# Rescheduling of the cross-moment reduction and strip summation on the vector engine in the window-attention phase

A Trainium2 kernel in raw Bass, reviewed for correctness before it was run.

## The reference

~~~python
import numpy as np
import jax
import jax.numpy as jnp
def _softmax(x, axis=-1):
    return jax.nn.softmax(x, axis=axis)
def _gelu(x):
    return jax.nn.gelu(x, approximate=True)
def _silu(x):
    return jax.nn.silu(x)
def _sigmoid(x):
    return jax.nn.sigmoid(x)
def _layernorm(x, axis=-1, eps=1e-5):
    m = jnp.mean(x, axis=axis, keepdims=True)
    v = jnp.var(x, axis=axis, keepdims=True)
    return (x - m) / jnp.sqrt(v + eps)
def _scatter_add(tgt, idx, src, axis=0):
    return tgt.at[idx].add(src)
def _segment_sum(src, seg, n):
    return jax.ops.segment_sum(src, seg, n)
kernel_name = 'mk_conv_preact_d2_conv_nchw96_cb91d3'
def setup_inputs(seed: int = 0):
    np.random.seed(seed)
    _w = jnp.asarray
    def _rec_inputs():
        import jax
        import jax.numpy as jnp
        _gk = jax.random.key(seed)
        x = -4.65e-05 + 0.9999 * jax.random.normal(jax.random.fold_in(_gk, 1), (8, 96, 256, 256), jnp.float32)
        return x
    x = _rec_inputs()
    def _L0_conv_setup():
        import jax, jax.numpy as jnp
        import numpy as np
        WS = 16
        NH = 8
        EPS = 1e-06
        BN_EPS = 1e-05
        def _l2norm(t):
            return t / jnp.linalg.norm(t, axis=-2, keepdims=True)
        key = jax.random.key(seed)
        k1, k2, k3 = jax.random.split(key, 3)
        B, C, H, W = (8, 96, 256, 256)
        x = jax.random.normal(k1, (B, C, H, W), dtype=jnp.float32)
        w_qkv = jax.random.normal(k2, (3 * C, C), dtype=jnp.float32) * (1.0 / np.sqrt(C))
        w_proj = jax.random.normal(k3, (C, C), dtype=jnp.float32) * (1.0 / np.sqrt(C))
        gamma = jnp.ones((C,), dtype=jnp.float32)
        beta = jnp.zeros((C,), dtype=jnp.float32)
        return {'x': x, 'w_qkv': w_qkv, 'w_proj': w_proj, 'gamma': gamma, 'beta': beta}
    _L0_conv_all = _L0_conv_setup()
    _L0_conv_in = {k: v for k, v in _L0_conv_all.items() if k in ('w_qkv', 'w_proj', 'gamma', 'beta', )}
    del _L0_conv_all
    def _L1_conv_setup():
        import jax, jax.numpy as jnp
        import numpy as np
        WT_LEVELS = 3
        def haar2d(x):
            a = x[:, :, 0::2, 0::2]
            b = x[:, :, 0::2, 1::2]
            c = x[:, :, 1::2, 0::2]
            d = x[:, :, 1::2, 1::2]
            ll = (a + b + c + d) * 0.5
            lh = (a - b + c - d) * 0.5
            hl = (a + b - c - d) * 0.5
            hh = (a - b - c + d) * 0.5
            return jnp.stack([ll, lh, hl, hh], axis=2)
        def ihaar2d(co):
            ll, lh, hl, hh = (co[:, :, 0], co[:, :, 1], co[:, :, 2], co[:, :, 3])
            a = (ll + lh + hl + hh) * 0.5
            b = (ll - lh + hl - hh) * 0.5
            c = (ll + lh - hl - hh) * 0.5
            d = (ll - lh - hl + hh) * 0.5
            B, C, h, w = ll.shape
            top = jnp.stack([a, b], axis=-1).reshape(B, C, h, 2 * w)
            bot = jnp.stack([c, d], axis=-1).reshape(B, C, h, 2 * w)
            return jnp.stack([top, bot], axis=3).reshape(B, C, 2 * h, 2 * w)
        def dwconv(x, w):
            return jax.lax.conv_general_dilated(x, w, (1, 1), 'SAME', dimension_numbers=('NCHW', 'OIHW', 'NCHW'), feature_group_count=x.shape[1])
        key = jax.random.key(seed)
        ks = jax.random.split(key, 5)
        B, C, H, W, K, L = (8, 96, 224, 224, 5, WT_LEVELS)
        x = jax.random.normal(ks[0], (B, C, H, W), jnp.float32)
        base_w = jax.random.normal(ks[1], (C, 1, K, K), jnp.float32) * 0.1
        base_b = jax.random.normal(ks[2], (C,), jnp.float32) * 0.01
        base_scale = jnp.ones((1, C, 1, 1), jnp.float32)
        wconv_w = jax.random.normal(ks[3], (L, 4 * C, 1, K, K), jnp.float32) * 0.1
        wscale = jnp.full((L, 1, 4 * C, 1, 1), 0.1, jnp.float32)
        return {'x': x, 'base_w': base_w, 'base_b': base_b, 'base_scale': base_scale, 'wconv_w': wconv_w, 'wscale': wscale}
    _L1_conv_all = _L1_conv_setup()
    _L1_conv_in = {k: v for k, v in _L1_conv_all.items() if k in ('base_w', 'base_b', 'base_scale', 'wconv_w', 'wscale', )}
    del _L1_conv_all
    return {
        "x": x,
        "L0_conv_w_qkv": _L0_conv_in["w_qkv"],
        "L0_conv_w_proj": _L0_conv_in["w_proj"],
        "L0_conv_gamma": _L0_conv_in["gamma"],
        "L0_conv_beta": _L0_conv_in["beta"],
        "L1_conv_base_w": _L1_conv_in["base_w"],
        "L1_conv_base_b": _L1_conv_in["base_b"],
        "L1_conv_base_scale": _L1_conv_in["base_scale"],
        "L1_conv_wconv_w": _L1_conv_in["wconv_w"],
        "L1_conv_wscale": _L1_conv_in["wscale"],
    }
def reference(x, L0_conv_w_qkv, L0_conv_w_proj, L0_conv_gamma, L0_conv_beta, L1_conv_base_w, L1_conv_base_b, L1_conv_base_scale, L1_conv_wconv_w, L1_conv_wscale):
    import jax
    import jax.numpy as jnp
    def _L0_conv_ref(x, w_qkv, w_proj, gamma, beta):
        import jax, jax.numpy as jnp
        import numpy as np
        WS = 16
        NH = 8
        EPS = 1e-06
        BN_EPS = 1e-05
        def _l2norm(t):
            return t / jnp.linalg.norm(t, axis=-2, keepdims=True)
        B, C, H, W = x.shape
        ws, nh = (WS, NH)
        d = C // nh
        Hp = (H + ws - 1) // ws * ws
        Wp = (W + ws - 1) // ws * ws
        if (Hp, Wp) != (H, W):
            x = jnp.pad(x, ((0, 0), (0, 0), (0, Hp - H), (0, Wp - W)))
        hh, ww = (Hp // ws, Wp // ws)
        qkv = jnp.einsum('oc,bchw->bohw', w_qkv, x)
        qkv = qkv.reshape(B, 3, nh, d, hh, ws, ww, ws)
        qkv = qkv.transpose(1, 0, 4, 6, 2, 3, 5, 7).reshape(3, B * hh * ww, nh, d, ws * ws)
        q, k, v = (qkv[0], qkv[1], qkv[2])
        q = _l2norm(q).transpose(0, 1, 3, 2)
        k = _l2norm(k)
        ksum = k.sum(axis=-1) + EPS
        tailor = 1.0 / (ws * ws + jnp.einsum('bhnc,bhc->bhn', q, ksum))
        kv = jnp.einsum('bhmn,bhcn->bhmc', k, v)
        attn = jnp.einsum('bhnm,bhmc->bhcn', q, kv)
        attn = attn + v.sum(axis=-1, keepdims=True)
        attn = attn * tailor[:, :, None, :]
        out = attn.reshape(B, hh, ww, nh, d, ws, ws)
        out = out.transpose(0, 3, 4, 1, 5, 2, 6).reshape(B, C, Hp, Wp)
        out = out[:, :, :H, :W]
        y = jnp.einsum('oc,bchw->bohw', w_proj, out)
        mean = y.mean(axis=(0, 2, 3), keepdims=True)
        var = y.var(axis=(0, 2, 3), keepdims=True)
        y = (y - mean) * jax.lax.rsqrt(var + BN_EPS)
        y = y * gamma[None, :, None, None] + beta[None, :, None, None]
        return y
    def _L1_conv_ref(x, base_w, base_b, base_scale, wconv_w, wscale):
        import jax, jax.numpy as jnp
        import numpy as np
        WT_LEVELS = 3
        def haar2d(x):
            a = x[:, :, 0::2, 0::2]
            b = x[:, :, 0::2, 1::2]
            c = x[:, :, 1::2, 0::2]
            d = x[:, :, 1::2, 1::2]
            ll = (a + b + c + d) * 0.5
            lh = (a - b + c - d) * 0.5
            hl = (a + b - c - d) * 0.5
            hh = (a - b - c + d) * 0.5
            return jnp.stack([ll, lh, hl, hh], axis=2)
        def ihaar2d(co):
            ll, lh, hl, hh = (co[:, :, 0], co[:, :, 1], co[:, :, 2], co[:, :, 3])
            a = (ll + lh + hl + hh) * 0.5
            b = (ll - lh + hl - hh) * 0.5
            c = (ll + lh - hl - hh) * 0.5
            d = (ll - lh - hl + hh) * 0.5
            B, C, h, w = ll.shape
            top = jnp.stack([a, b], axis=-1).reshape(B, C, h, 2 * w)
            bot = jnp.stack([c, d], axis=-1).reshape(B, C, h, 2 * w)
            return jnp.stack([top, bot], axis=3).reshape(B, C, 2 * h, 2 * w)
        def dwconv(x, w):
            return jax.lax.conv_general_dilated(x, w, (1, 1), 'SAME', dimension_numbers=('NCHW', 'OIHW', 'NCHW'), feature_group_count=x.shape[1])
        B, C, H, W = x.shape
        cur = x
        level_coeffs = []
        for i in range(WT_LEVELS):
            co = haar2d(cur)
            cur = co[:, :, 0]
            h, w = co.shape[-2:]
            flat = co.reshape(B, C * 4, h, w)
            flat = dwconv(flat, wconv_w[i]) * wscale[i]
            level_coeffs.append(flat.reshape(B, C, 4, h, w))
        next_ll = jnp.zeros_like(level_coeffs[-1][:, :, 0])
        for i in reversed(range(WT_LEVELS)):
            co = level_coeffs[i].at[:, :, 0].add(next_ll)
            next_ll = ihaar2d(co)
        base = dwconv(x, base_w) * base_scale + base_b.reshape(1, C, 1, 1)
        return base + next_ll
    def _gn(v, G=32, eps=1e-5):
        B_, C_, H_, W_ = v.shape
        g = v.reshape(B_, G, C_ // G, H_, W_)
        m = jnp.mean(g, axis=(2, 3, 4), keepdims=True)
        s = jnp.var(g, axis=(2, 3, 4), keepdims=True)
        return ((g - m) / jnp.sqrt(s + eps)).reshape(v.shape)
    def _ln_c(v, eps=1e-6):
        m = jnp.mean(v, axis=1, keepdims=True)
        s = jnp.var(v, axis=1, keepdims=True)
        return (v - m) / jnp.sqrt(s + eps)
    def _ln_t(v, eps=1e-5):
        m = jnp.mean(v, axis=-1, keepdims=True)
        s = jnp.var(v, axis=-1, keepdims=True)
        return (v - m) / jnp.sqrt(s + eps)
    def _to_tokens(v):
        B_, C_, H_, W_ = v.shape
        return v.reshape(B_, C_, H_ * W_).transpose(0, 2, 1)
    def _from_tokens(t, like):
        B_, C_, H_, W_ = like.shape
        return t.transpose(0, 2, 1).reshape(B_, C_, H_, W_)
    x = x + _L0_conv_ref(_gn(x), L0_conv_w_qkv, L0_conv_w_proj, L0_conv_gamma, L0_conv_beta)
    x = x + _L1_conv_ref(_gn(x), L1_conv_base_w, L1_conv_base_b, L1_conv_base_scale, L1_conv_wconv_w, L1_conv_wscale)
    return x
_drawn_inputs = setup_inputs
def setup_inputs(seed=0):
    import zlib
    import numpy as np
    out = dict(_drawn_inputs(seed))
    spreads = {'L0_conv_gamma': (1.0, 0.2),
     'L0_conv_beta': (0.0, 0.1),
     'L1_conv_base_scale': (1.0, 0.2),
     'L1_conv_wscale': (0.10000000149011612, 0.6)}
    factors = {'L1_conv_base_b': 8.0}
    for name, (base, spread) in spreads.items():
        noise = np.random.default_rng([zlib.crc32(name.encode()), seed]).standard_normal(out[name].shape)
        drawn = base * np.exp(spread * noise) if base else spread * noise
        out[name] = jnp.asarray(drawn.astype(out[name].dtype))
    for name, factor in factors.items():
        out[name] = (out[name] * factor).astype(out[name].dtype)
    return out
~~~

## The kernel before

This version passed the check below.

Parts that the change does not touch are left out, as marked.

~~~python
from contextlib import ExitStack
import concourse.bass as bass
from concourse import mybir
F32 = mybir.dt.float32
F32R = mybir.dt.float32r
ALU = mybir.AluOpType
ACT = mybir.ActivationFunctionType
AX = mybir.AxisListType
B, C, H, W = 8, 96, 256, 256
WS, NH = 16, 8
HD = C // NH
GROUPS = 32
ROWS_STRIP = WS
STRIPS_IMG = H // ROWS_STRIP
STRIPS = B * STRIPS_IMG
STRIP = ROWS_STRIP * W
PAIRS = W // WS // 2
WIN = WS * WS
TOK = 2 * WIN
TG = TOK // 128
LAST = STRIPS * PAIRS
STAT = 6
GN_EPS, BN_EPS, K_EPS = 1e-5, 1e-5, 1e-6
TAPS = 5
HALF = W // 2
WROWS = 64
HALO = 4
OROWS = 52
WINDOWS = -(-H // OROWS)
PAIRW = -(-WINDOWS // 2)
IMGS = 4
SETS = B // IMGS
ZW = HALF + 4
# ... lines 34 to 37 left out
NPAR = 2 + 2 * B
# ... lines 39 to 42 left out
def wt_attention_kernel(nc, x, wqkv_t, wp_t, gamma, beta, base_w, base_b, base_scale, wconv, wscale,
                        ident, gmean, head96, head8, keps, down, up, inside, out):
    y_dram = nc.dram_tensor("y_scratch", [B, C, H, W], F32, kind="Internal").ap()
    vec1 = nc.dram_tensor("vec1", [C, NV1 * V1], F32, kind="Internal").ap()
    vec2 = nc.dram_tensor("vec2", [C, NV2 * V2], F32, kind="Internal").ap()
    vec3 = nc.dram_tensor("vec3", [C, NV2 * V2], F32, kind="Internal").ap()
    par_dram = nc.dram_tensor("params", [C, NPAR], F32, kind="Internal").ap()
    x_strips = x.rearrange("b c (s r) w -> b s c (r w)", r=ROWS_STRIP)
    y_strips = y_dram.rearrange("b c (s r) w -> b s c (r w)", r=ROWS_STRIP)
    with ExitStack() as ctx:
        def sb(name, shape):
            return ctx.enter_context(nc.sbuf_tensor(name, shape, F32))
        def sem(name):
            return ctx.enter_context(nc.semaphore(name))
# ... lines 57 to 65 left out
        with ExitStack() as ph:
            xs = ph.enter_context(nc.sbuf_tensor("xs0", [C, 2, STRIP], F32))
            stat_x = ph.enter_context(nc.sbuf_tensor("stat_x", [C, B, 128 * STAT], F32))
            pads = ph.enter_context(nc.sbuf_tensor("pads", [C, NV1 * V1 + 2 * NV2 * V2], F32))
# ... lines 70 to 72 left out
            def ps_(name, shape):
                return ph.enter_context(nc.psum_tensor(name, shape, F32))
            def sem_(name):
                return ph.enter_context(nc.semaphore(name))
            def sb_(name, shape):
                return ph.enter_context(nc.sbuf_tensor(name, shape, F32))
# ... lines 79 to 231 left out
        stat_y = until_params.enter_context(nc.sbuf_tensor("stat_y", [C, LAST * STAT], F32))
        with ExitStack() as ph:
            xs = ph.enter_context(nc.sbuf_tensor("xs1", [C, 2, STRIP], F32))
            ys = ph.enter_context(nc.sbuf_tensor("ys", [C, 2, STRIP], F32))
            def ps_(name, shape):
                return ph.enter_context(nc.psum_tensor(name, shape, F32))
            def sem_(name):
                return ph.enter_context(nc.semaphore(name))
            def sb_(name, shape):
                return ph.enter_context(nc.sbuf_tensor(name, shape, F32))
            QR = C + NH
            wqkv_sb = sb_("wqkv_sb", [C, 3 * C])
            wqkv_hi, wqkv_lo = (ph.enter_context(nc.sbuf_tensor(n, [C, 3 * C], F32R)) for n in ("wqkv_hi", "wqkv_lo"))
            xn_hi, xn_lo = (ph.enter_context(nc.sbuf_tensor(n, [C, 2, TOK], F32R)) for n in ("xn_hi", "xn_lo"))
# ... lines 246 to 272 left out
            GW = C + 1
# ... lines 274 to 289 left out
            y_ready, y_copied, y_counted, xy_counted = (sem_(n) for n in ("y_ready", "y_copied", "y_counted", "xy_counted"))
            xy_summed = sem_("xy_summed")
            y_placed, pool_turn, pe_turn, act_turn = (sem_(n) for n in ("y_placed", "pool_turn", "pe_turn", "act_turn"))
            block = ph.enter_context(nc.Block())
# ... lines 294 to 318 left out
            def _(act):
# ... lines 320 to 327 left out
                def copy_y(n, j, first=False):
                    u = n * PAIRS + j
                    if not first:
                        act.wait_ge(xy_counted, u - 1)
                        act.wait_ge(y_placed, u - 1)
# ... lines 333 to 336 left out
                def step(n, k, j, first=False, last=False, load_no=None):
                    u = n * PAIRS + j
                    if not (first and j < 2):
                        copy_rb(u - 2)
                    act.wait_ge(kv_ready, u + 1)
                    s_.activation(ksq[:].rearrange("p (g c) -> p g c", g=TG), ps_kv[:, :, 0:C], ACT.Square
                                  ).then_inc(ksq_ready, 1)
                    s_.activation(v_sb[:, :, 0:C], ps_kv[:, :, C:2 * C], ACT.Copy).then_inc(v_copied, 1)
                    if not (first and j < 1):
                        copy_den(u - 1, (j - 1) % 2)
                    act.wait_ge(kss_ready, u + 1)
# ... lines 348 to 350 left out
                    s_.activation(qsq[:], ps_q[:], ACT.Square).then_inc(qsq_ready, 1)
                    if not (first and j < 2):
                        nn, _, jj = back(n, k, j, 2)
                        copy_y(nn, jj, first and j < 4)
                    if not (first and j < 1):
                        spread(u - 1)
                    if j + 3 == PAIRS and not last:
                        act.wait_ge(x_in[1 - k], load_no)
                    act.wait_ge(qss_ready, u + 1)
                    s_.activation(q_sb[C:QR, j % 2, :], ps_qn[C:QR, :], ACT.Sqrt).then_inc(qn_ready, 1)
                    if j + 3 < PAIRS:
                        normalise(n, k, j + 3)
                    elif not last:
                        normalise(n + 1, 1 - k, j + 3 - PAIRS)
                def copy_den(u, slot):
# ... lines 366 to 378 left out
                for j in range(3):
                    normalise(0, 0, j)
                for k in range(2):
                    for j in range(PAIRS):
                        step(k, k, j, first=k == 0, load_no=16 * (k + 1))
                with act.Fori(1, STRIPS // 2 - 1) as m:
                    for k in range(2):
                        for j in range(PAIRS):
                            step(m * 2 + k, k, j, load_no=(m + 1 + k) * 16)
                m = STRIPS // 2 - 1
                for k in range(2):
                    for j in range(PAIRS):
                        step(2 * m + k, k, j, last=k == 1, load_no=16 * (m + 1 + k))
                copy_rb(LAST - 2)
                copy_den(LAST - 1, 1)
                copy_y(STRIPS - 1, PAIRS - 2)
                spread(LAST - 1)
                copy_rb(LAST - 1)
                copy_y(STRIPS - 1, PAIRS - 1)
            @block.gpsimd
            def _(pool):
                nc.gpsimd.memset(khat[:, :, C:QR], 1.0).then_inc(ones_set, 1)
                nc.gpsimd.memset(v_sb[:, :, C:C + 1], 1.0).then_inc(ones_set, 1)
                def leading(u, j, first=False):
                    pool.wait_ge(xn_ready, u + 1)
                    if not first:
                        pool.wait_ge(q_ready, u - 1)
                    pool.sem_inc(pool_turn, 1)
                    nc.gpsimd.tensor_copy(xn_hi[:, j % 2, :], xn[:, j, :]).then_inc(xhi_ready, 1)
                def place(n, k, j, stored_no=None):
                    if j == 0 and stored_no is not None:
                        pool.wait_ge(y_stored[k], stored_no)
                    pool.wait_ge(y_copied, n * PAIRS + j + 1)
                    pool.sem_inc(pool_turn, 1)
                    dst = ys[:, k, :].rearrange("p (r g c) -> p g r c", r=WS, c=WS)[:, 2 * j:2 * j + 2]
                    nc.gpsimd.tensor_copy(dst, yt[:, j % 2, :].rearrange("p (g r c) -> p g r c", g=2, r=WS)
                                          ).then_inc(y_placed, 1)
                def strips(m, first=False, last=False):
                    for k in range(2):
                        for j in range(PAIRS):
                            n = m * 2 + k
                            if not (last and k == 1 and j >= PAIRS - 2):
                                leading(n * PAIRS + (j + 2), (j + 2) % PAIRS)
                            if j >= 2:
                                place(n, k, j - 2, None if first else m * 16)
                            elif not (first and k == 0):
                                place(n - 1, 1 - k, j - 2 + PAIRS)
                leading(0, 0, True)
                leading(1, 1, True)
                strips(0, first=True)
                with pool.Fori(1, STRIPS // 2 - 1) as m:
                    strips(m)
                strips(STRIPS // 2 - 1, last=True)
                for j in (PAIRS - 2, PAIRS - 1):
                    place(STRIPS - 1, 1, j)
            @block.tensor
            def _(pe):
                mm = nc.tensor.matmul
                def split(out_, w, xx, last=False):
                    (w_hi_, w_lo_), (x_hi_, x_lo_) = w, xx
                    mm(out_, w_hi_, x_hi_, start=True, stop=False)
                    mm(out_, w_hi_, x_lo_, start=False, stop=False)
                    return mm(out_, w_lo_, x_hi_, start=False, stop=True)
                def project_q(u, j, first):
                    if not first:
                        pe.wait_ge(q_copied, u)
                    split(ps_q[:], (wqkv_hi[:, 0:C], wqkv_lo[:, 0:C]), (xn_hi[:, j % 2, :], xn_lo[:, j % 2, :])
                          ).then_inc(q_ready, 1)
                def project_kv(u, j, back):
                    pe.wait_ge(xlo_ready, u + 1)
                    for g in range(TG):
                        at = slice(g * 128, (g + 1) * 128)
                        last = split(ps_kv[:, g, 0:2 * C], (xn_hi[:, j % 2, at], xn_lo[:, j % 2, at]),
                                     (wqkv_hi[:, C:3 * C], wqkv_lo[:, C:3 * C]))
                        if g == 0 and back:
                            turn_back(u - 2)
                    last.then_inc(kv_ready, 1)
                def numerators(u, j):
                    pe.wait_ge(qn_ready, u + 1)
                    pe.wait_ge(gm_ready, u + 1)
                    for w in range(2):
                        last = mm(ps_nums[j % 2][:, w * WIN:(w + 1) * WIN], kv_sb[:, w, :], q_sb[:, j % 2, w * WIN:(w + 1) * WIN],
                                  start=True, stop=True)
                    last.then_inc(num_ready, 1)
                def turn_den(u):
                    pe.wait_ge(den_copied, u + 1)
                    pe.sem_inc(pe_turn, 1)
                    for g in range(TG):
                        last = nc.tensor.transpose(den_at[:, g * NH:(g + 1) * NH], den_sb[C:QR, g * 128:(g + 1) * 128],
                                                   ident_sb[C:QR, C:QR])
                    last.then_inc(den_ready, 1)
                def turn_back(u):
                    pe.wait_ge(rdenx_ready, u + 1)
                    for g in range(TG):
                        last = nc.tensor.transpose(ps_rb[0:C, g * 128:(g + 1) * 128], rden_x[:, g, :], ident_sb[:])
                    last.then_inc(rb_ready, 1)
                def q_norms(u):
                    pe.wait_ge(qsq_ready, u + 1)
                    mm(ps_qn[C:QR, :], head8_sb[0:C, :], qsq[:], start=True, stop=True).then_inc(qss_ready, 1)
                def kv_sums(u):
                    pe.wait_ge(khat_ready, u + 1)
                    pe.wait_ge(v_copied, u + 1)
                    for g in range(TG):
                        w = g // 2
                        last = mm(ps_g[0:QR, w * GW:(w + 1) * GW], khat[:, g, :], v_sb[:, g, :], start=g % 2 == 0,
                                  stop=g % 2 == 1)
                    last.then_inc(g_ready, 1)
                def project_y(u, first):
                    pe.wait_ge(att_ready, u + 1)
                    if not first:
                        pe.wait_ge(y_copied, u)
                    mm(ps_y, wp_sb[:], att[:], start=True, stop=True).then_inc(y_ready, 1)
                def step(u, j, first=False):
                    one, two = not (first and j < 1), not (first and j < 2)
                    project_kv(u, j, two)
                    if one:
                        numerators(u - 1, j - 1)
                    project_q(u, j, not one)
                    if two:
                        project_y(u - 2, first and j == 2)
                    if one:
                        turn_den(u - 1)
                    q_norms(u)
                    kv_sums(u)
                pe.wait_ge(w_in, 80)
                pe.wait_ge(w_split, 1)
                pe.wait_ge(ones_set, 2)
                for j in range(PAIRS):
                    step(j, j, first=True)
                with pe.Fori(1, STRIPS) as n:
                    for j in range(PAIRS):
                        step(n * PAIRS + j, j)
                turn_back(LAST - 2)
                numerators(LAST - 1, PAIRS - 1)
                project_y(LAST - 2, False)
                turn_den(LAST - 1)
                turn_back(LAST - 1)
                project_y(LAST - 1, False)
            @block.vector
            def _(dve):
                v = nc.vector
                def invert_den(u):
                    dve.wait_ge(den_ready, u + 1)
                    v.reciprocal(rden[:], den_at).then_inc(rden_ready, 1)
                def square_sums(u):
                    dve.wait_ge(ksq_ready, u + 1)
                    v.tensor_reduce(knorm[:, 0, :], ksq[:].rearrange("p (h c) -> p h c", c=HD), AX.X, ALU.add
                                    ).then_inc(kss_ready, 1)
                def unit_k(u):
                    dve.wait_ge(kn_ready, u + 1)
                    v.reciprocal(knorm[:, 2, :], knorm[:, 1, :]).then_inc(krec_ready, 1)
                    dve.wait_ge(krec_ready, u + 1)
                    v.tensor_tensor(khat[:, :, 0:C].rearrange("p g (h c) -> p g h c", c=HD),
                                    ps_kv[:, :, 0:C].rearrange("p g (h c) -> p g h c", c=HD),
                                    knorm[:, 2, :].rearrange("p (g h) -> p g h", g=TG).unsqueeze(3).to_broadcast(
                                        [128, TG, NH, HD]), ALU.mult).then_inc(khat_ready, 1)
                def attend(u, slot):
                    dve.wait_ge(rb_copied, u + 1)
                    v.tensor_tensor(att[:], ps_nums[slot][0:C, :], rb_sb[:], ALU.mult).then_inc(att_ready, 1)
                def window_sums(u):
                    dve.wait_ge(g_ready, u + 1)
                    g = ps_g[0:QR, 0:2 * GW].rearrange("p (w c) -> p w c", w=2)
                    v.tensor_tensor(kv_sb[:, :, 0:C], g[:, :, 0:C], head96_sb[:].unsqueeze(1).to_broadcast([QR, 2, C]), ALU.mult)
                    for w in range(2):
                        last = v.scalar_tensor_tensor(out=kv_sb[:, w, C:QR], in0=g[:, w, C:C + 1].to_broadcast([QR, NH]),
                                                      scalar=keps_sb[:], in1=head8_sb[:], op0=ALU.add, op1=ALU.mult)
                    last.then_inc(gm_ready, 1)
                def count_y(u, j):
                    dve.wait_ge(y_copied, u + 1)
                    v.bn_stats(stat_y[:, bass.ds(u * STAT, STAT)], yt[:, j % 2, :]).then_inc(y_counted, 1)
                def count_xy(u, j):
                    v.tensor_tensor_reduce(out=junk[:], in0=yt[:, j % 2, :], in1=xn[:, j, :], scale=1.0, scalar=0.0,
                                           op0=ALU.mult, op1=ALU.add, accum_out=cxy8[:, 0, j:j + 1]
                                           ).then_inc(xy_counted, 1)
                def sum_strip(n):
                    dve.wait_ge(xy_counted, (n + 1) * PAIRS)
                    v.tensor_reduce(cxy_strip[:, bass.ds(n, 1)], cxy8[:, 0, :], AX.X, ALU.add).then_inc(xy_summed, 1)
                def trailing(u, j):
                    dve.wait_ge(xhi_ready, u + 1)
                    v.tensor_tensor(xn_lo[:, j % 2, :], xn[:, j, :], xn_hi[:, j % 2, :].bitcast(F32), ALU.subtract
                                    ).then_inc(xlo_ready, 1)
                def step(u, j, n, first=False, last=False):
                    if not (first and j < 2):
                        attend(u - 2, j % 2)
                    square_sums(u)
                    unit_k(u)
                    if not (first and j < 1):
                        invert_den(u - 1)
                    if not (last and j >= PAIRS - 2):
                        trailing(u + 2, (j + 2) % PAIRS)
                    window_sums(u)
                    if not (first and j < 2):
                        count_y(u - 2, (j - 2) % PAIRS)
                        count_xy(u - 2, (j - 2) % PAIRS)
                        if j == 1:
                            sum_strip(n - 1)
                            dve.wait_ge(xy_summed, n)
                dve.wait_ge(w_in, 80)
                dve.wait_ge(w_hi, 1)
                v.tensor_tensor(wqkv_lo[:], wqkv_sb[:], wqkv_hi[:].bitcast(F32), ALU.subtract).then_inc(w_split, 1)
                trailing(0, 0)
                trailing(1, 1)
                for j in range(PAIRS):
                    step(j, j, 0, first=True)
                with dve.Fori(1, STRIPS - 1) as n:
                    for j in range(PAIRS):
                        step(n * PAIRS + j, j, n)
                for j in range(PAIRS):
                    step(LAST - PAIRS + j, j, STRIPS - 1, last=True)
                attend(LAST - 2, 0)
                invert_den(LAST - 1)
                count_y(LAST - 2, PAIRS - 2)
                count_xy(LAST - 2, PAIRS - 2)
                attend(LAST - 1, 1)
                count_y(LAST - 1, PAIRS - 1)
                count_xy(LAST - 1, PAIRS - 1)
                sum_strip(STRIPS - 1)
                dve.wait_ge(xy_summed, STRIPS)
                dve.wait_ge(y_counted, LAST)
        with ExitStack() as ph:
            def sb_(name, shape):
                return ph.enter_context(nc.sbuf_tensor(name, shape, F32))
            def sem_(name):
                return ph.enter_context(nc.semaphore(name))
            mv = sb_("mv2", [C, B, 2])
            mean_y, var_y, cxy, mean_n = (sb_(n, [C, B]) for n in ("mean_y", "var_y", "cxy", "mean_n"))
            tmp, m1, v1, r1 = (sb_(n, [C, B]) for n in ("tmp", "m1", "v1", "r1"))
            s1 = sb_("s1", [C, 8])
            par = sb_("par", [C, NPAR])
            ps_m = ph.enter_context(nc.psum_tensor("ps_m2", [C, 512], F32))
            ps_v = ph.enter_context(nc.psum_tensor("ps_v2", [C, 512], F32))
            veps, sd, means, gmeans, vars_, gvars, par_set, par_out, chain = (
                sem_(n) for n in ("veps2", "sd2", "means2", "gmeans2", "vars2", "gvars2", "par_set", "par_out", "chain2"))
            block = ph.enter_context(nc.Block())
            @block.scalar
            def _(act):
                act.wait_ge(veps, 1)
                nc.scalar.activation(s1[:, 2:3], s1[:, 1:2], ACT.Sqrt).then_inc(sd, 1)
                act.wait_ge(veps, 2)
                nc.scalar.activation(tmp[:], v1[:], ACT.Sqrt).then_inc(sd, 1)
            @block.tensor
            def _(pe):
                pe.wait_ge(means, 1)
                nc.tensor.matmul(ps_m[:, 0:B], gmean_sb[:], m1[:], start=True, stop=True).then_inc(gmeans, 1)
                pe.wait_ge(vars_, 1)
                nc.tensor.matmul(ps_v[:, 0:B], gmean_sb[:], v1[:], start=True, stop=True).then_inc(gvars, 1)
            @block.sync
            def _(sp):
                sp.wait_ge(par_set, 1)
                sp.dma_start(par_dram, par[:]).then_inc(par_out, 16)
                sp.wait_ge(par_out, 16)
            @block.vector
            def _(dve):
                v = nc.vector
                steps = [0]
                def link(ins):
                    steps[0] += 1
                    ins.then_inc(chain, 1)
                    dve.wait_ge(chain, steps[0])
                def tt(o, a, b, op):
                    link(v.tensor_tensor(o, a, b, op))
                n_img = float(H * W)
                for b in range(B):
                    last = v.bn_aggr(mv[:, b, :], stat_y[:, b * 128 * STAT:(b + 1) * 128 * STAT])
                link(last)
                v.tensor_copy(mean_y[:], mv[:, :, 0])
                link(v.tensor_copy(var_y[:], mv[:, :, 1]))
                link(v.tensor_reduce(s1[:, 0:1], mean_y[:], AX.X, ALU.add))
                link(v.tensor_scalar(s1[:, 0:1], s1[:, 0:1], 1.0 / B, None, ALU.mult))
                link(v.tensor_scalar(tmp[:], mean_y[:], s1[:, 0:1], None, ALU.subtract))
                tt(tmp[:], tmp[:], tmp[:], ALU.mult)
                tt(tmp[:], tmp[:], var_y[:], ALU.add)
                link(v.tensor_reduce(s1[:, 1:2], tmp[:], AX.X, ALU.add))
                link(v.tensor_scalar(s1[:, 1:2], s1[:, 1:2], 1.0 / B, BN_EPS, ALU.mult, ALU.add))
                dve.sem_inc(veps, 1)
                dve.wait_ge(sd, 1)
                link(v.reciprocal(s1[:, 3:4], s1[:, 2:3]))
                tt(s1[:, 4:5], s1[:, 3:4], gb[:, 0:1], ALU.mult)
                tt(s1[:, 5:6], s1[:, 0:1], s1[:, 4:5], ALU.mult)
                tt(s1[:, 5:6], gb[:, 1:2], s1[:, 5:6], ALU.subtract)
                link(v.tensor_reduce(cxy[:], cxy_strip[:].rearrange("p (b s) -> p b s", b=B), AX.X, ALU.add))
                tt(mean_n[:], mean_x[:], gm0[:], ALU.subtract)
                tt(mean_n[:], mean_n[:], r0[:], ALU.mult)
                tt(mean_n[:], mean_n[:], mean_y[:], ALU.mult)
                link(v.scalar_tensor_tensor(out=cxy[:], in0=cxy[:], scalar=1.0 / n_img, in1=mean_n[:], op0=ALU.mult,
                                            op1=ALU.subtract))
                link(v.reciprocal(tmp[:], r0[:]))
                tt(cxy[:], cxy[:], tmp[:], ALU.mult)
                link(v.scalar_tensor_tensor(out=m1[:], in0=mean_y[:], scalar=s1[:, 4:5], in1=mean_x[:], op0=ALU.mult,
                                            op1=ALU.add))
                link(v.tensor_scalar(m1[:], m1[:], s1[:, 5:6], None, ALU.add))
                dve.sem_inc(means, 1)
                link(v.tensor_scalar(tmp[:], var_y[:], s1[:, 4:5], None, ALU.mult))
                link(v.scalar_tensor_tensor(out=tmp[:], in0=cxy[:], scalar=2.0, in1=tmp[:], op0=ALU.mult, op1=ALU.add))
                link(v.scalar_tensor_tensor(out=v1[:], in0=tmp[:], scalar=s1[:, 4:5], in1=var_x[:], op0=ALU.mult,
                                            op1=ALU.add))
                dve.wait_ge(gmeans, 1)
                tt(tmp[:], m1[:], ps_m[:, 0:B], ALU.subtract)
                link(v.tensor_copy(m1[:], ps_m[:, 0:B]))
                tt(tmp[:], tmp[:], tmp[:], ALU.mult)
                tt(v1[:], v1[:], tmp[:], ALU.add)
                dve.sem_inc(vars_, 1)
                dve.wait_ge(gvars, 1)
                link(v.tensor_scalar(v1[:], ps_v[:, 0:B], GN_EPS, None, ALU.add))
                dve.sem_inc(veps, 1)
                dve.wait_ge(sd, 2)
                link(v.reciprocal(r1[:], tmp[:]))
                link(v.tensor_scalar(tmp[:], m1[:], s1[:, 5:6], -1.0, ALU.subtract, ALU.mult))
                tt(par[:, 2 + B:2 + 2 * B], tmp[:], r1[:], ALU.mult)
                link(v.tensor_copy(par[:, 2:2 + B], r1[:]))
                link(v.tensor_copy(par[:, 0:1], s1[:, 4:5]))
                tt(par[:, 1:2], s1[:, 5:6], gb[:, 2:3], ALU.add)
                dve.sem_inc(par_set, 1)
        until_params.close()
        with ExitStack() as ph:
            def ps_(name, shape):
                return ph.enter_context(nc.psum_tensor(name, shape, F32))
            def sem_(name):
                return ph.enter_context(nc.semaphore(name))
            def sb_(name, shape):
                return ph.enter_context(nc.sbuf_tensor(name, shape, F32))
            def sbr_(name, shape):
                return ph.enter_context(nc.sbuf_tensor(name, shape, F32R))
            LO, HI = 1, 0
            x1 = [sb_(f"x1_{g}", [128, PAIRW, IMGS, W]) for g in range(SETS)]
            xb = sb_("xb", [128, PAIRW, IMGS, W])
            yb = sb_("yb", [128, PAIRW, IMGS, W])
            ob = sb_("ob", [128, PAIRW, IMGS, W])
            z = sb_("z", [128, WINDOWS, IMGS, HALF])
            zb = [[sbr_(f"zb{g}_{h}", [128, WINDOWS, IMGS, ZW]) for h in range(2)] for g in range(SETS)]
            raw1 = sb_("raw1", [128, 2 * TAPS, WROWS])
            raw2 = sb_("raw2", [128, 2 * TAPS, HALF])
            raw3 = sb_("raw3", [128, 2 * TAPS, HALF])
            mat1 = [[sbr_(f"mat1_{k}_{h}", [128, TAPS, 2 * WROWS]) for h in range(2)] for k in range(2)]
            mat2 = [[sbr_(f"mat2_{k}_{h}", [128, 2, TAPS, HALF]) for h in range(2)] for k in range(2)]
            mat3 = [[sbr_(f"mat3_{k}_{h}", [128, 2, TAPS, HALF]) for h in range(2)] for k in range(2)]
            prm = [sb_(f"prm_{k}", [128, NPAR]) for k in range(2)]
            shift = [sb_(f"shift_{k}", [128, PAIRW, B]) for k in range(2)]
            down_sb = sbr_("down_sb", [128, WINDOWS, HALF])
            up_sb = sbr_("up_sb", [128, WINDOWS, 2 * WROWS])
            inside_sb = sb_("inside_sb", [128, PAIRW])
            ll1 = sb_("ll1", [128, IMGS, HALF])
            in2 = sb_("in2", [128, 2, IMGS, HALF // 2])
            in3 = sb_("in3", [128, 2, IMGS, HALF // 4])
            in2_p = [sbr_(f"in2_{h}", [128, 2, IMGS, HALF // 2 + 4]) for h in range(2)]
            in3_p = [sbr_(f"in3_{h}", [128, 2, IMGS, HALF // 4 + 4]) for h in range(2)]
            next_p = [sbr_(f"next_{h}", [128, IMGS * HALF]) for h in range(2)]
            s3 = sb_("s3", [128, IMGS * HALF // 4])
            up3 = sb_("up3", [128, IMGS * HALF // 4, 2])
            low2 = sb_("low2", [128, IMGS * HALF // 2])
            next_ll = sb_("next_ll", [128, IMGS * HALF // 2, 2])
            ps_w = [ps_(f"ps_w{t}", [128, IMGS * HALF]) for t in range(WINDOWS)]
            ps_ll = ps_("ps_ll", [128, IMGS * HALF])
            ps_2 = ps_("ps_2", [128, 2, IMGS * HALF // 2])
            ps_3 = ps_("ps_3", [128, 2, 256])
            prm_in = [sem_(f"prm_in{k}") for k in range(2)]
            pool_turn, sp_turn = sem_("pool_turn_c"), sem_("sp_turn")
            raw_in, mats_hi, mats_ready = sem_("raw_in"), sem_("mats_hi"), sem_("mats_ready")
            const_in, zeroed = sem_("constc_in"), sem_("zeroed")
            xy_in, down_set = sem_("xy_in"), sem_("down_set")
            z_hi, z_lo, in2_hi, in2_lo, in3_hi, in3_lo, next_hi, next_lo = (
                sem_(n) for n in ("z_hi", "z_lo", "in2_hi", "in2_lo", "in3_hi", "in3_lo", "next_hi", "next_lo"))
            x1_ready, shift_ready, z_act, z_dve = (sem_(n) for n in ("x1_ready", "shift_ready", "z_act", "z_dve"))
            ll_ready, ll_copied, in2_ready, in3_ready = (sem_(n) for n in ("ll_ready", "ll_copied", "in2_ready", "in3_ready"))
            l3_ready, s3_copied, up3_ready, l2_ready, low2_ready, next_ready = (
                sem_(n) for n in ("l3_ready", "s3_copied", "up3_ready", "l2_ready", "low2_ready", "next_ready"))
            win_ready = sem_("win_ready")
            out_ready = sem_("out_ready")
            LEAD = 3 * WINDOWS
            stored = sem_("stored")
            block = ph.enter_context(nc.Block())
            NLOAD = 2 * WINDOWS * 16
            NRAW = (4 + 2 + 4) * 16
            def zero_pads(eng):
                for t_ in (xb, yb, *zb[0], *zb[1], *in2_p, *in3_p):
                    eng.memset(t_[:].bitcast(F32), 0.0).then_inc(zeroed, 1)
            N_ZERO = 2 + 2 * SETS + 4
            down_raw = z[:, 0:2].rearrange("p t b w -> p (t b w)")[:, 0:WINDOWS * HALF].rearrange(
                "p (t w) -> p t w", t=WINDOWS)
            up_raw = z[:, 2:4].rearrange("p t b w -> p (t b w)")[:, 0:WINDOWS * HALF].rearrange(
                "p (t w) -> p t w", t=WINDOWS)
            @block.sync
            def _(sp):
                for dst, src in ((down_raw, down), (up_raw, up), (inside_sb[:], inside)):
                    sp.dma_start(dst, src).then_inc(const_in, 16)
                def load_prm(c, k):
                    sp.dma_start(prm[k][:], bass.AP(tensor=par_dram.tensor, offset=c * NPAR, ap=[[0, 128], [1, NPAR]])
                                 ).then_inc(prm_in[k], 16)
                def load_raw(c):
                    for ia in range(2):
                        for q in range(2):
                            first = q * WROWS + ia
                            sp.dma_start(raw1[first:first + WROWS - 1:2, :, :],
                                         bass.AP(tensor=vec1.tensor,
                                                 offset=c * (NV1 * V1) + ((2 * ia + q) * 2 * TAPS * V1 + 2),
                                                 ap=[[2, WROWS // 2], [V1, 2 * TAPS], [1, WROWS]])).then_inc(raw_in, 16)
                    for ia in range(2):
# ... lines 776 to 799 left out
                def group(m, k, g, last=False):
                    c = m * 2 + k
                    if not (last and k == 1):
                        sp.wait_ge(x1_ready, m * (4 * PAIRW) + (2 * k + g + 2) * PAIRW)
                        sp.sem_inc(sp_turn, 1)
# ... lines 805 to 856 left out
            DVE_T = range(3)
            ACT_T = range(3, WINDOWS)
            N_ACT = WINDOWS + len(ACT_T)
            def next_group(m, k, g):
                return (m, k, 1) if g == 0 else (m, 1, 0) if k == 0 else (m + 1, 0, 0)
            def groups(steps):
                def pair(m, end=False):
                    for k in range(2):
                        for g in range(SETS):
                            steps(m, k, g, end and (k, g) == (1, 1))
                return pair
            @block.scalar
            def _(act):
# ... lines 870 to 887 left out
                def steps(m, k, g, last):
# ... lines 889 to 895 left out
                    nc.scalar.activation(in3_p[HI][:, :, :, 2:2 + HALF // 4], in3[:], ACT.Copy).then_inc(in3_hi, 1)
                    if not last:
                        even(m2, k2, g2, DVE_T)
                    act.wait_ge(l3_ready, qn + 1)
                    nc.scalar.activation(s3[:], ps_3[:, 0, 0:IMGS * HALF // 4], ACT.Copy).then_inc(s3_copied, 1)
                    if not last:
                        even(m2, k2, g2, ACT_T)
                        odd(k2, g2)
                    act.wait_ge(next_ready, qn + 1)
                    nc.scalar.activation(next_p[HI][:], next_ll[:].rearrange("p n c -> p (n c)"), ACT.Copy
                                         ).then_inc(next_hi, 1)
                    if not last:
                        leading(qn + 1, g2, range(WINDOWS))
                even(0, 0, 0, range(WINDOWS))
# ... lines 910 to 961 left out
            def _(dve):
# ... lines 963 to 1031 left out
                def steps(m, k, g, last):
                    qn = m * 4 + (2 * k + g)
                    m2, k2, g2 = next_group(m, k, g)
                    down_levels(qn)
                    if not last:
                        make_x1(m2, k2, g2)
                        odd(m2, k2, g2)
                    up_levels(qn)
                    next_trailing(qn)
                    if not last:
                        trailing(qn + 1, g2, range(WINDOWS))
                    finish(qn, k, g)
# ... lines 1044 to 1055 left out
def kernel(**inputs):
# ... lines 1057 to 1096 left out
    args = [nc.dram_tensor(f"in_{k}", v.shape, mybir.dt.from_np(v.dtype), kind="ExternalInput").ap()
            for k, v in feeds.items()]
    out = nc.dram_tensor("out_0", (B, C, H, W), F32, kind="ExternalOutput").ap()
# ... lines 1100 to 1103 left out
~~~

## The change

The product reduction of projected output against normalised input (`count_xy`) moves one trip later. It now sits between `square_sums` and `unit_k`, where the vector engine would otherwise wait for ScalarE to return the key norms. The per-strip sum moves from j = 1 to j = 2, and its completion wait comes after other independent work. An extra `count_xy(LAST - 3, PAIRS - 3)` in the tail drains the deeper pipeline.

~~~diff
--- before.py
+++ after.py
@@ -560,20 +560,22 @@
                 def step(u, j, n, first=False, last=False):
                     if not (first and j < 2):
                         attend(u - 2, j % 2)
                     square_sums(u)
+                    if not (first and j < 3):
+                        count_xy(u - 3, (j - 3) % PAIRS)
                     unit_k(u)
+                    if j == 2 and not first:
+                        sum_strip(n - 1)
                     if not (first and j < 1):
                         invert_den(u - 1)
                     if not (last and j >= PAIRS - 2):
                         trailing(u + 2, (j + 2) % PAIRS)
+                    if j == 2 and not first:
+                        dve.wait_ge(xy_summed, n)
                     window_sums(u)
                     if not (first and j < 2):
                         count_y(u - 2, (j - 2) % PAIRS)
-                        count_xy(u - 2, (j - 2) % PAIRS)
-                        if j == 1:
-                            sum_strip(n - 1)
-                            dve.wait_ge(xy_summed, n)
                 dve.wait_ge(w_in, 80)
                 dve.wait_ge(w_hi, 1)
                 v.tensor_tensor(wqkv_lo[:], wqkv_sb[:], wqkv_hi[:].bitcast(F32), ALU.subtract).then_inc(w_split, 1)
                 trailing(0, 0)
@@ -586,8 +588,9 @@
                 for j in range(PAIRS):
                     step(LAST - PAIRS + j, j, STRIPS - 1, last=True)
                 attend(LAST - 2, 0)
                 invert_den(LAST - 1)
+                count_xy(LAST - 3, PAIRS - 3)
                 count_y(LAST - 2, PAIRS - 2)
                 count_xy(LAST - 2, PAIRS - 2)
                 attend(LAST - 1, 1)
                 count_y(LAST - 1, PAIRS - 1)
~~~

## The check

The check is the build for the chip, then a run in the instruction-level simulator with its race detector on. The run must end, and the outputs must be finite and agree with the reference within bounds. The ways it can end:

A. it passes
B. a data race: two accesses to the same memory (SBUF, PSUM or DRAM) that nothing orders, a PSUM bank conflict among them
C. a semaphore race: a wait that different increments can meet, or an increment or clear that is not ordered with a wait and can change what the wait sees
D. deadlock or hang: instructions wait on each other for ever, whether the build finds the cycle, the simulator stops, or the run times out
E. NaN or inf turns up in an output or on the way
F. wrong values: finite, but they differ from the reference by more than the check allows
G. a read of memory that was never written or still holds another tile's data, or an access out of bounds
H. the build refuses the kernel: no space, an operand or instruction that the hardware rules do not allow, or a check of the builder such as low-precision accumulation
I. the chip stops the program with an error

## The review, before the run

**Counts of `xy_counted`.** The first strip runs `count_xy` for u = 0..4 at j = 3..7. Every later step u runs it for u-3. The last strip ends at LAST-4, and the tail adds LAST-3, LAST-2 and LAST-1, for a total of LAST = 1024. At j = 2 of strip n, `count_xy(8n-1)` has just been issued, so `sum_strip(n - 1)` waits for exactly 8n. In the last strip it waits for (STRIPS-1)*8, and LAST-8 have been issued. The final `sum_strip` waits for LAST. All of these can be met.

**Indices.** `(j - 3) % PAIRS` gives columns 5, 6, 7 for j = 0, 1, 2, the end of the previous strip. The parity matches u-3, so the right `yt` slot is read. `count_xy` makes no other use of `u`, so the loop needs no new register expression.

**`yt`.** ScalarE writes it. `count_xy(u-3)` runs after `count_y(u-3)` waited for `y_copied` one step earlier. The next writer of the slot is `copy_y(u-1)`, which waits for `act.wait_ge(xy_counted, u - 1)`. In its own numbering that means the reduction two tokens earlier, so it is `count_xy(u-3)`. Safe.

**`xn`.** `normalise` for u+3 reuses the slot of u-5. In the same ScalarE step `copy_y(u-2)` has already waited for `xy_counted` >= u-3, which covers `count_xy(u-4)`. The start-up steps that skip the wait write slots not used before. At j = 5 slot 0 is reused and the count is at least 2. Safe.

**Deadlock.** ScalarE reaches `copy_y(u-2)` only after `kss_ready` >= u+1. That follows all of VectorE step u-1, where `count_xy(u-4)` now sits, so the later position adds no cycle. In the tail, `copy_y(LAST-2)` needs `count_xy(LAST-4)`, which is in the last loop step. `copy_y(LAST-1)` needs `count_xy(LAST-3)`, which is issued before `count_y(LAST-2)` blocks. `invert_den(LAST-1)` depends on `copy_den`, which precedes both copies on ScalarE. No cycle.

**`cxy8`.** `sum_strip` waits for all eight accumulators. `dve.wait_ge(xy_summed, n)` at j = 2 precedes the next overwrite of column 0 at j = 3. Safe.

**Other orderings that leaned on `xy_counted`.** No `xy_counted` increment now comes earlier in VectorE program order, so a waiter on `xy_counted` learns at least as much as before. The waits on `khat_ready`, `rden_ready`, `gm_ready` and `xlo_ready` keep their order relative to one another.

**Least trusted: `junk` in the tail.** Every `count_xy` writes the same `junk[:]` on VectorE.
- In the loop, `dve.wait_ge(krec_ready, u + 1)` follows each reduction. The awaited reciprocal is issued after it, so its completion covers the reduction too.
- In the old tail, `attend` separated two reductions. Its completion came back through `project_y`, `copy_y` and `y_copied`.
- In the new tail, `count_xy(LAST-3)` and `count_xy(LAST-2)` are separated only by `count_y(LAST-2)`. Its wait traces back to `attend(LAST-2)`, which is issued before `count_xy(LAST-3)`, and to `xy_counted` >= LAST-3, which covers only `count_xy(LAST-4)`. No semaphore proves the first `junk` write complete before the second.

The two writes are in program order on one in-order engine, and nobody reads `junk`. The Trainium skill's VectorE page measures a same-engine hazard only for read-after-write. This fails only if the detector also demands a semaphore for same-engine write-after-write. The visible code neither confirms nor excludes that.

**Hidden placement.** The definition of `junk` is not shown. If it shared storage with another buffer, moving its writes could matter, but nothing visible suggests that.

**Numerics and build.** Operands, shapes and summation order are unchanged. The second vector operand still starts at the same partition, and there is no new allocation. Back-to-back waits before one instruction already occurred in the old code.

Chances: A 64%, B 26%, C 2%, D 3%, E 1%, F 2%, G 1%, H 1%, I 0%.

Forecast: A

## The result

The version failed with a data race.

~~~text
RaceCondition: Single-core race (core 0)
WRITE(junk) without proper synchronization with prior op WRITE(junk) which is DVE instruction #13449, but this WRITE is only synchronized with DVE instructions through #13447.
Prior Instruction I-3432 : DVE TENSOR_TENSOR_REDUCE out=[dt.float32@junk_set:[[512, 96], [1, 512]], dt.float32@cxy8_set+5:[[16, 96], [1, 1]]] in=[dt.float32@yt_set+512:[[1024, 96], [1, 512]], dt.float32@xn_set+2560:[[4096, 96], [1, 512]], 0, 1] isa_opcode=174 verify=True op_name=TENSOR_TENSOR_REDUCE rd1_en=True subdim=0 shape=CustomDveShape.TTSS imm2=0.0 row=1 perf_max=0 stateful=False 
Current Instruction I-3435 : DVE TENSOR_TENSOR_REDUCE out=[dt.float32@junk_set:[[512, 96], [1, 512]], dt.float32@cxy8_set+6:[[16, 96], [1, 1]]] in=[dt.float32@yt_set:[[1024, 96], [1, 512]], dt.float32@xn_set+3072:[[4096, 96], [1, 512]], 0, 1] isa_opcode=174 verify=True op_name=TENSOR_TENSOR_REDUCE rd1_en=True subdim=0 shape=CustomDveShape.TTSS imm2=0.0 row=1 perf_max=0 stateful=False 
~~~

## The repair

A later version passed the same check. Against the failing version:

~~~diff
--- before.py
+++ after.py
@@ -585,21 +585,23 @@
                 with dve.Fori(1, STRIPS - 1) as n:
                     for j in range(PAIRS):
                         step(n * PAIRS + j, j, n)
                 for j in range(PAIRS):
                     step(LAST - PAIRS + j, j, STRIPS - 1, last=True)
                 attend(LAST - 2, 0)
                 invert_den(LAST - 1)
                 count_xy(LAST - 3, PAIRS - 3)
                 count_y(LAST - 2, PAIRS - 2)
+                dve.wait_ge(xy_counted, LAST - 2)
                 count_xy(LAST - 2, PAIRS - 2)
                 attend(LAST - 1, 1)
                 count_y(LAST - 1, PAIRS - 1)
+                dve.wait_ge(xy_counted, LAST - 1)
                 count_xy(LAST - 1, PAIRS - 1)
                 sum_strip(STRIPS - 1)
                 dve.wait_ge(xy_summed, STRIPS)
                 dve.wait_ge(y_counted, LAST)
         with ExitStack() as ph:
             def sb_(name, shape):
                 return ph.enter_context(nc.sbuf_tensor(name, shape, F32))
             def sem_(name):
                 return ph.enter_context(nc.semaphore(name))
~~~

## Which parts matter

Each of these was run through the same check:

- only the part of the repair at lines 594 to 594 (from `count_xy(LAST - 2, PAIRS - 2)`) of the failing version: passed the check
- only the part of the repair at lines 597 to 597 (from `count_xy(LAST - 1, PAIRS - 1)`) of the failing version: failed with a data race, as before

## Why

**The fault.** Every `count_xy` writes the whole of `junk[:]`. The failing tail reads:

`attend(LAST - 2, 0)`
`invert_den(LAST - 1)`
`count_xy(LAST - 3, PAIRS - 3)`
`count_y(LAST - 2, PAIRS - 2)`
`count_xy(LAST - 2, PAIRS - 2)`

Between the two reductions stands only `count_y`, and its wait traces back only to vector instructions older than the first reduction.

**Placing the message.** The prior instruction writes `cxy8_set+5` and reads `yt_set+512`. That is column 5 and the odd slot, so j = PAIRS - 3. The current one writes `cxy8_set+6` from slot 0, so j = PAIRS - 2.

Columns 5 and 6 also follow each other inside the loop, at j = 0 and j = 1 of the next strip. There, ten vector instructions lie between them:
- two in `unit_k`
- one each in `invert_den` and `trailing`
- three in `window_sums`
- one each in `count_y`, `attend` and `square_sums`

I-3432 and I-3435 leave room for two. The pair is therefore in the tail, around `count_y(LAST - 2, PAIRS - 2)`.

**What the engine knew.** That `count_y` waits for `y_copied` to reach LAST - 1. The increment comes from `copy_y(STRIPS - 1, PAIRS - 2)`, which follows `project_y(LAST - 2, False)`. `project_y` waits on `att_ready`, which `attend(LAST - 2, 0)` raised. The same `copy_y` waits for `xy_counted` to reach LAST - 3, which proves only `count_xy` up to LAST - 4.

The last vector instruction proven complete is therefore `attend(LAST - 2, 0)`. If waits are not numbered, `attend`, the reciprocal and the first reduction are #13447, #13448 and #13449. That matches "only synchronized with DVE instructions through #13447". The numbering rule is inferred. The body lines of `copy_y` that would show its wait on `y_ready` are left out.

**Why the old order passed.** `count_xy(LAST - 3)` ran in the last loop step, before `attend(LAST - 2, 0)`. The same chain through `att_ready` then covered it. The change moved it after `attend` and so out of the chain. Inside the loop each moved reduction is followed by `dve.wait_ge(krec_ready, u + 1)`. The reciprocal awaited there is issued after the reduction, so the loop stays ordered.

**The repair.** `dve.wait_ge(xy_counted, LAST - 2)` does the work. `count_xy(LAST - 3)` raises the count to exactly LAST - 2, so the wait proves the first `junk` write complete before the second starts. It is a true ordering edge and does not merely hide the report. Alone it passed the check.

`dve.wait_ge(xy_counted, LAST - 1)` has nothing to do with the fault. Alone it failed as before. It is redundant because `attend(LAST - 1, 1)` stands between the last two reductions. `count_y(LAST - 1, PAIRS - 1)` waits on a chain that starts from that `attend`, which covers `count_xy(LAST - 2)`.

**Not settled.** No run shows whether moving `count_xy(LAST - 3, PAIRS - 3)` ahead of `attend(LAST - 2, 0)` would also pass. By the argument above it should (not run).

## On a chip

Harm is unlikely: both writes come from one in-order engine, no line shown reads `junk`, and the accumulator outputs go to different columns of `cxy8`. This rests on the code shown and on the Trainium skill's "VectorE: DVE Perf Modes" page, which measures stale data for a same-engine read after a write and reports no measurement of two writes to the same bytes; no chip run is shown.

## The review in hindsight

The review found the exact place and cause: "No semaphore proves the first `junk` write complete before the second." It still chose A, giving B 26%.

What went wrong was the weight given to its condition: "This fails only if the detector also demands a semaphore for same-engine write-after-write. The visible code neither confirms nor excludes that." The condition was stated correctly, and it held. The visible code gave a weak hint. As far as the lines shown tell, `dve.wait_ge(xy_summed, n)` serves only to guard the vector engine's own read of `cxy8` in `sum_strip` against its own later overwrite in `count_xy`. That is a same-engine hazard other than read-after-write, and the kernel pays for a wait there. The hint proves nothing about the detector, because in the old order the next step's `krec_ready` wait already covered that pair.

The review had also worked out that every other consecutive pair of `junk` writes, in the loop and in the old passing tail, had a completion chain between them. One uncovered pair among many covered ones, under a race detector, deserved more weight than the absence of any reader of `junk`.

The counts, the `yt` and `xn` reuse and the absence of a deadlock were not contradicted, since one added wait made the version pass.

## What to carry to other kernels

When a vector-engine instruction is moved later on its own engine, list every buffer it writes, scratch outputs that nobody reads included, and find for each next write the semaphore chain that starts at or after the moved instruction, or, where the same engine makes that write, an explicit drain between the two. A wait between two writes by one engine helps only if the chain of increments that meets it goes back to the completion of an instruction of that engine issued no earlier than the first write; the last increment of the chain may come from another engine and prove nothing about that write. This detector demanded such a chain for two writes by the vector engine, so program order alone did not pass. Check the tail of a software pipeline on its own, because the waits that cover the loop body may be missing there.
